# A change to a kernel

A Trainium2 kernel in raw Bass. Each change is traced through the code before it is run; then its result is given, and at the end why.

## The inputs

From the reference program:

~~~python
kernel_name = 'mk_flamingo_gated_d2_seqx_r8_682f0c'
~~~

The reference program's inputs, by name, type and shape:

~~~text
x: float32 [8, 128, 256]
ctx_2048: float32 [8, 128, 256]
g_xattn: float32 [2]
g_ffn: float32 [2]
L0_ffn_base_W: float32 [256, 256]
L0_ffn_router_W: float32 [32, 256]
L0_ffn_A: float32 [64, 256]
L0_ffn_B: float32 [256, 64]
L0_ffn_biases: float32 [64]
L1_xattn_ssm_kernel: float32 [16, 256]
L1_xattn_D: float32 [16]
L1_ffn_W1: float32 [8, 256, 512]
L1_ffn_b1: float32 [8, 512]
L1_ffn_W2: float32 [8, 512, 512]
L1_ffn_b2: float32 [8, 512]
L1_ffn_W3: float32 [8, 512, 256]
L1_ffn_b3: float32 [8, 256]
L1_ffn_Wg: float32 [256, 8]
L1_ffn_bg: float32 [8]
~~~

## The kernel

This version passes the check below. Parts that the changes do not touch are left out, as marked.

~~~python
from contextlib import ExitStack
import concourse.bass as bass
from concourse import mybir
F32 = mybir.dt.float32
F32R = mybir.dt.float32r
BF16 = mybir.dt.bfloat16
I32 = mybir.dt.int32
U32 = mybir.dt.uint32
ALU = mybir.AluOpType
ACT = mybir.ActivationFunctionType
AX = mybir.AxisListType
P = 128
EPS = 1e-5
MASKED = -1e30
TAKEN = -3e38
def flamingo_two_layers(nc, x, ctx_2048, ctx_t, ctx_t_rev, g_xattn, g_ffn, lora_w, lora_bt, lora_biases,
                        ssm_kernel, ssm_d, w1, w2, w3, b1, b2, b3, wg, bg, head_halves, out):
    NB, S, DM = x.shape
    assert S == P and DM == 2 * P
    NH, HD = 16, DM // 16
    G = 4
    NG = NH // G
    NR = lora_biases.shape[0]
    NRT = NR // 2
    TOP = 8
    CH = ssm_d.shape[0]
    CD = P // CH
    L = DM
    NE, _, HF = w1.shape
    KF = HF // P
    NT = (2 * NB * S - NE) // P + NE
    SCALING = 2
    OH = 32
    sorted_x = nc.dram_tensor("sorted_x", [NT * P, DM], F32, kind="Internal").ap()
    sorted_y = nc.dram_tensor("sorted_y", [NT * P, DM], F32, kind="Internal").ap()
    kernels = nc.dram_tensor("kernels", [CH, P - 1 + L], F32, kind="Internal").ap()
    with ExitStack() as ctx:
        def sb(name, shape, dt=F32):
            return ctx.enter_context(nc.sbuf_tensor(name, shape, dt))
        def sem(name):
            return ctx.enter_context(nc.semaphore(name))
        X = sb("X", [P, NB, DM])
        HN = sb("HN", [P, NB, DM])
# ... lines 44 to 46 left out
        raw2 = sb("raw2", [P, KF, HF])
        raw3 = sb("raw3", [P, KF, DM])
        ident = sb("ident", [P, P])
        identb = sb("identb", [P, P], BF16)
        anti = sb("anti", [P, P])
        causal = sb("causal", [P, G, P], BF16)
        before = sb("before", [P, P], BF16)
        ones = sb("ones", [P, P], BF16)
        halves = sb("halves", [P, 2])
        gates = sb("gates", [P, 4])
        tg = sb("tg", [P, 4])
        lbias = sb("lbias", [P, NR])
        bgb = sb("bgb", [P, NE])
        wg_sb = sb("wg_sb", [P, 2, NE])
        stats = sb("stats", [P, NB, 6])
        mv = sb("mv", [P, NB, 2])
        ve = sb("ve", [P, NB])
        rstd = sb("rstd", [P, NB])
        minus_half = sb("minus_half", [P, NB])
        zeros = sb("zeros", [P, 2048])
        gl = sb("gl", [P, NB, NE])
        gexp = sb("gexp", [P, NB, NE + 2])
        gsum = sb("gsum", [P, NB])
        grec = sb("grec", [P, NB])
        top8 = sb("top8", [P, NB, 8])
        tidx = sb("tidx", [P, NB, 8], U32)
        wtok = sb("wtok", [P, NB, 2])
        pace = sb("pace", [P, 1])
        gelu_table = sb("gelu_table", [P, 1])
        iota8 = sb("iota8", [P, NE], I32)
        iota_rows = sb("iota_rows", [P, NE], I32)
        iota_rowsf = sb("iota_rowsf", [P, NE])
        iotat = sb("iotat", [P, 32], I32)
        iotatf = sb("iotatf", [P, 32])
        hot = sb("hot", [P, 2, NB, NE])
        chosen = sb("chosen", [P, NB, NE], BF16)
        over = sb("over", [P, NE, NE])
# ... lines 84 to 105 left out
        HT = sb("HT", [P, NB, 2, P])
        with ExitStack() as room:
            def sa(name, shape, dt=F32):
                return room.enter_context(nc.sbuf_tensor(name, shape, dt))
            C = sa("C", [P, NB, DM])
            ct = [sa(f"ct{p}", [P, 2, P]) for p in range(2)]
            va = [sa(f"va{p}", [P, NH, OH]) for p in range(2)]
            xn = [sa(f"xn{p}", [P, DM]) for p in range(2)]
            qh = [[sa(f"qh{p}{o}", [P, 2, P]) for o in range(2)] for p in range(2)]
            pr = [sa(f"pr{p}", [P, G, P]) for p in range(2)]
            pt = [sa(f"pt{p}", [P, G, P]) for p in range(2)]
            rsum = sa("rsum", [P, NH])
            mx = sa("mx", [P, 2, G])
            os_ = sa("os", [P, NG, P])
            on = sa("on", [P, DM])
        s2h = sb("s2h", [P, 2, KF, HF], F32R)
        s2l = sb("s2l", [P, 2, KF, HF], F32R)
        with ExitStack() as room:
            def sl(name, shape, dt=F32):
                return room.enter_context(nc.sbuf_tensor(name, shape, dt))
            LW = sl("LW", [P, 2, NRT + NR + DM])
            LB = sl("LB", [NR, DM])
# ... lines 128 to 136 left out
        with ExitStack() as room:
            def sc_(name, shape, dt=F32):
                return room.enter_context(nc.sbuf_tensor(name, shape, dt))
            kp = sc_("kp", [CH, P - 1 + L])
            dcol = sc_("dcol", [CH, 1])
            CT = sc_("CT", [P, 2, NB, P])
            QT = sc_("QT", [P, 2, NB, P])
# ... lines 144 to 146 left out
            YO = sc_("YO", [P, 2, NB, P])
# ... lines 148 to 158 left out
        bank = [ctx.enter_context(nc.psum_tensor(f"bank{i}", [P, 512], F32)) for i in range(8)]
# ... lines 160 to 175 left out
        var_done = sem("var_done")
        rstd_done = sem("rstd_done")
        xn_done = sem("xn_done")
        q_turned = sem("q_turned")
        qh_done = sem("qh_done")
        va_done = sem("va_done")
        scores_done = sem("scores_done")
        max_done = sem("max_done")
        shifted = sem("shifted")
        out_step = sem("out_step")
        probs_done = sem("probs_done")
        p_turned = sem("p_turned")
        pt_done = sem("pt_done")
        pv_done = sem("pv_done")
        os_done = sem("os_done")
        o_turned = sem("o_turned")
        attn_done = sem("attn_done")
        stats_done = sem("stats_done")
        normed = sem("normed")
        h_turned = sem("h_turned")
        ht_done = sem("ht_done")
        routed = sem("routed")
        sig_done = sem("sig_done")
        gated = sem("gated")
        g_turned = sem("g_turned")
        mgt_done = sem("mgt_done")
        ffn_done = sem("ffn_done")
        x2_done = sem("x2_done")
        kv_done = sem("kv_done")
        conv_done = sem("conv_done")
        z_done = sem("z_done")
        yo_done = sem("yo_done")
        y_turned = sem("y_turned")
        x3_done = sem("x3_done")
        logits_done = sem("logits_done")
        gexp_done = sem("gexp_done")
        gshift_done = sem("gshift_done")
# ... lines 213 to 244 left out
        CREDIT = 8
# ... lines 246 to 251 left out
        def of(s, n):
            assert s.name in ringed
            return n + CREDIT
        def give_credit(eng, sems):
            for s in sems:
                eng.sem_inc(s, CREDIT)
        GROUPS = NB * NG
        def run_groups(eng, step):
            for t in range(-NG, NG):
                step(t, t % (2 * NG), t // NG)
            with eng.Fori(0, (NB - 2) // 2) as i:
                for q in range(NG, 3 * NG):
                    step(i * 2 * NG + q, q % (2 * NG), i * 2 + q // NG)
            for t in range(GROUPS - NG, GROUPS + NG + 1):
                step(t, t % (2 * NG), t // NG)
        def within(t, n):
            return not isinstance(t, int) or 0 <= t < n
        FULL = 1
        PAIRS = (NT - 4) // 2
        def run_steps(eng, step):
            for t in range(-4, FULL):
                step(t, t % 2, t // 2)
            with eng.Fori(0, PAIRS) as i:
                for q in range(FULL, FULL + 2):
                    step(i * 2 + q, q % 2, i + q // 2)
            for t in range(FULL + 2 * PAIRS, NT + 1):
                step(t, t % 2, t // 2)
        def exists(t):
            return not isinstance(t, int) or 0 <= t < NT
        block = ctx.enter_context(nc.Block())
        def to_all(ap, n):
            return bass.AP(ap.tensor, ap.offset, [[0, P], [1, n]])
        N_SMALL = 4
        FIRST = 2
        N_CLEAR = 2 * -(-NT * DM // 2048)
        @block.sync
        def _(sp):
            def context_turned(i, p):
                src = ctx_t[bass.ds(2 * i + p, 1), :, :].rearrange("o (c p) s -> p (o c) s", p=P)
                sp.dma_start(ct[p][:, :, :], src).then_inc(loaded_ct[p], 16)
            sp.dma_start(X[:, 0:FIRST, :], x[0:FIRST].rearrange("b p d -> p b d")).then_inc(loaded_x[0], 16)
            sp.dma_start(halves[:, :], head_halves).then_inc(loaded_scales, 16)
# ... lines 294 to 303 left out
            with sp.Fori(1, NB // 2) as i:
                for p in range(2):
                    sp.wait_ge(scores_done, of(scores_done, i * 2 * NG + (p * NG - NG)))
                    context_turned(i, p)
            sp.dma_start(LW[:, :, :], lora_w.rearrange("(c p) n -> p c n", p=P)).then_inc(loaded_lora, 16)
# ... lines 309 to 329 left out
            sp.wait_ge(scattered[0], 16 * NB)
            def step(t, par, half):
                if exists(t + 4):
                    sp.wait_ge(x_turned, of(x_turned, t + 3))
                    if isinstance(t, int) and t + 4 == 1:
                        sp.wait_ge(scattered[1], 16 * NB)
                    sp.dma_start(xg[par][:, :], sorted_x[bass.ts(t + 4, P), :]).then_inc(loaded_xg[par], 16)
                if exists(t - 1):
                    sp.wait_ge(y_done, of(y_done, t))
                    sp.dma_start(sorted_y[bass.ts(t - 1, P), :], yt[1 - par][:, :]).then_inc(stored_y[1 - par], 16)
# ... lines 340 to 347 left out
        def _(pool):
            give_credit(pool, by_pool)
            n_after = [0]
            def after(ins):
                n_after[0] += 1
                ins.then_inc(pool_step, 1)
                pool.wait_ge(pool_step, n_after[0])
            pool.memset(minus_half[:, :], -0.5)
# ... lines 356 to 373 left out
            norms = [0]
            def inverse_deviation(first, end):
                norms[0] += 1
                pool.wait_ge(var_done, norms[0])
                pool.tensor_tensor(rstd[:, first:end], ve[:, first:end], minus_half[:, first:end], ALU.pow).then_inc(rstd_done, 1)
            def inverse_deviations():
                inverse_deviation(0, NB // 2)
                inverse_deviation(NB // 2, NB)
# ... lines 382 to 391 left out
            def split(e, k):
                raw, high, low, loaded, done = parts[k]
                pool.wait_ge(loaded, (e + 1) * 16)
                pool.tensor_scalar(high[:, e % 2, :, :], raw[:, :, :], 1.0, 1.0, ALU.mult, ALU.mult).then_inc(done, 1)
                pool.wait_ge(done, 2 * e + 1)
                pool.tensor_tensor(low[:, e % 2, :, :], raw[:, :, :], high[:, e % 2, :, :].bitcast(F32),
                                   ALU.subtract).then_inc(done, 1)
                if e + 1 < NE:
                    pool.wait_ge(done, 2 * e + 2)
                    pool.dma_start(raw[:, :, :], (w1, w2, w3)[k][e + 1].rearrange("(c p) n -> p c n", p=P)).then_inc(loaded, 16)
            def values(i, p):
                pool.wait_ge(pv_done, of(pv_done, i * 2 * NG + (p * NG - NG)))
                pool.wait_ge(loaded_c, 16)
                src = C[:, bass.ds(2 * i + p, 1), :].rearrange("p o (h d) -> p (o h) d", d=HD)
                pool.tensor_copy(va[p][:, :, 0:HD], src).then_inc(va_done, 1)
            for p in range(2):
                values(0, p)
# ... lines 409 to 418 left out
            def products(i, p):
                pool.wait_ge(conv_done, of(conv_done, i * 4 + (2 * p - 2)))
                for c in range(2):
                    kk = CT[:, c, :, bass.ds((2 * i + p) * CD, CD)]
                    o = kv[p][:, c, :, :].rearrange("p b (i j) -> p b i j", j=CD)
                    shape = [P, NB, CD, CD]
                    pool.tensor_tensor(o, kk.unsqueeze(3).broadcast_to(shape), kk.unsqueeze(2).broadcast_to(shape),
                                       ALU.mult).then_inc(kv_done, 1)
            pool.wait_ge(loaded_ctx_rev, 16 * NB)
            for p in range(2):
# ... lines 429 to 439 left out
            for k in range(2):
                for b in range(NB):
                    pool.indirect_dma_start(out=sorted_x, out_offset=bass.IndirectOffsetOnAxis(ap=slots[:, k, b:b + 1], axis=0),
                                            in_=HN[:, b, :], in_offset=None).then_inc(scattered[k], 16)
            pool.wait_ge(plan_done, 1)
            for e in range(2, NE):
                last = pool.value_load(tiles_to_i[0:1, e - 2:e - 1], min_val=1, max_val=NT)
                for k, passed in enumerate((l1_done, l2_done, l3_done)):
                    pool.wait_ge(passed, of(passed, last))
                    pool.tensor_tensor(pace[:, :], onesr[:, 0:1], onesr[:, 0:1], ALU.mult)
                    split(e, k)
            def gather(k, dst, done):
                for b in range(NB):
                    pool.indirect_dma_start(out=dst[:, b, :], out_offset=None, in_=sorted_y,
                                            in_offset=bass.IndirectOffsetOnAxis(ap=slots[:, k, b:b + 1], axis=0)
                                            ).then_inc(done[b], 16)
            def tiles_stored(e):
                n = pool.value_load(tiles_to_i[0:1, e:e + 1], min_val=e + 1, max_val=NT)
                for p in range(2):
                    pool.wait_ge(stored_y[p], (n + 1 - p) // 2 * 16)
                    after(pool.tensor_tensor(pace[:, :], onesr[:, 0:1], onesr[:, 0:1], ALU.mult))
            tiles_stored(NE - 2)
            for k in range(2):
                pool.wait_ge(scattered[k], 16 * NB)
            gather(0, HN, [gathered_low] * NB)
            tiles_stored(NE - 1)
            gather(1, gy, gathered)
        @block.tensor
        def _(pe):
            give_credit(pe, by_pe)
            MASKS_AT_START = 6
            TQ, TO, SB, PTB, OB = bank[0], bank[1], bank[2:4], bank[4:6], bank[6:8]
            pe.wait_ge(consts, 1)
            def warm_up(n, o):
                for _ in range(n):
                    pe.matmul(o[:, :], ones[:, :], causal[:, :, :].rearrange("p g k -> p (g k)"), start=True, stop=True)
            warm_up(5, TO)
            def step(t, n, b):
                p, r = n // NG, n % NG
                if within(t, GROUPS):
                    if r == 0:
                        pe.wait_ge(loaded_ct[p], 16 * (b // 2 + 1) if isinstance(b, int) else b * 8 + (16 - 8 * p))
                        pe.wait_ge(qh_done, of(qh_done, b * 2 + 2))
                    pe.wait_ge(shifted, of(shifted, t - 1))
                    o = SB[n % 2]
                    for _ in range(MASKS_AT_START if isinstance(t, int) and t < NG else 1):
                        pe.matmul(o[:, :], identb[:, :], causal[:, :, :].rearrange("p g k -> p (g k)"), start=True, stop=False,
                                  skip_group_check=True)
                    for j in range(G):
                        c, odd = j // 2, j % 2
                        last = pe.matmul(o[:, j * P:(j + 1) * P], qh[p][odd][32 * r:32 * r + 32, c, :],
                                         ct[p][32 * r:32 * r + 32, c, :], start=False, stop=(j == G - 1), skip_group_check=True)
                    last.then_inc(scores_done, 1)
                if within(t - 2, GROUPS):
                    pe.wait_ge(probs_done, of(probs_done, t - 1))
                    pe.wait_ge(pt_done, of(pt_done, t - 3))
                    for j in range(G):
                        last = pe.transpose(PTB[n % 2][:, j * P:(j + 1) * P], pr[n % 2][:, j, :], ident[:, :])
                    last.then_inc(p_turned, 1)
                if within(t - 3, GROUPS):
                    m = (n - 3) % (2 * NG)
                    pm, rm = m // NG, m % NG
                    if rm == 0:
                        pe.wait_ge(va_done, of(va_done, b + 1))
                        pe.wait_ge(os_done, of(os_done, b - 1))
                    pe.wait_ge(pt_done, of(pt_done, t - 2))
                    for j in range(G):
                        h = 8 * (j // 2) + 2 * rm + j % 2
                        last = pe.matmul(OB[pm][32 * j:32 * j + 32, rm * P:(rm + 1) * P], va[pm][:, h, :], pt[m % 2][:, j, :],
                                         start=True, stop=True, skip_group_check=True)
                    last.then_inc(pv_done, 1)
                if r == 1 and within(b + 1, NB):
                    pe.wait_ge(xn_done, of(xn_done, b + 2))
                    pe.wait_ge(qh_done, of(qh_done, b * 2 + 2))
                    for c in range(2):
                        last = pe.transpose(TQ[:, c * P:(c + 1) * P], xn[1 - p][:, c * P:(c + 1) * P], ident[:, :])
                    last.then_inc(q_turned, 1)
                if r == 3 and within(b - 1, NB):
                    pe.wait_ge(os_done, of(os_done, b))
                    pe.wait_ge(attn_done, of(attn_done, b - 1))
                    for k in range(NG):
                        last = pe.transpose(TO[:, k * P:(k + 1) * P], os_[:, k, :], ident[:, :])
                    last.then_inc(o_turned, 1)
            run_groups(pe, step)
            pairs = [0]
            def turn_norm(banks, use=None):
                first = 2 * pairs[0]
                def use_pair(k):
                    if use:
                        pe.wait_ge(ht_done, first // 2 + k + 1)
                        use(2 * k)
                        use(2 * k + 1)
                for b in range(NB):
                    pe.wait_ge(normed, first + b + 1)
                    if b >= 4 and b % 2 == 0:
                        pe.wait_ge(ht_done, pairs[0] - 1)
                    for c in range(2):
                        last = pe.transpose(banks[(b // 2) % 2][:, (2 * (b % 2) + c) * P:(2 * (b % 2) + c + 1) * P],
                                            HN[:, b, c * P:(c + 1) * P], ident[:, :])
                    if b % 2:
                        pairs[0] += 1
                        last.then_inc(h_turned, 1)
                        if b > 1:
                            use_pair(b // 2 - 1)
                use_pair(NB // 2 - 1)
            warm_up(10, bank[4])
            pe.wait_ge(loaded_lora, 16)
            pe.wait_ge(loaded_small, 16 * N_SMALL)
            NW = NRT + NR
            turn_norm(bank[0:2])
            for b in range(NB):
                if b % 2 == 0:
                    pe.wait_ge(ht_done, b // 2 + 1)
                for c in range(2):
                    last = pe.matmul(bank[2 + b // 4][:, (b % 4) * P:(b % 4) * P + NW], HT[:, b, c, :], LW[:, c, 0:NW],
                                     start=(c == 0), stop=(c == 1), skip_group_check=True)
                if b % 4 == 3:
                    last.then_inc(routed, 1)
            pe.wait_ge(attn_done, of(attn_done, NB))
            for b in range(NB):
                o = bank[4 + b // 2][:, (b % 2) * DM:(b % 2 + 1) * DM]
                for c in range(2):
                    pe.matmul(o, HT[:, b, c, :], LW[:, c, NW:NW + DM], start=(b % 2 == 0 and c == 0), stop=False,
                              skip_group_check=True)
            for b in range(NB):
                pe.wait_ge(gated, b + 1)
# ... lines 566 to 568 left out
            for b in range(NB):
                o = bank[4 + b // 2][:, (b % 2) * DM:(b % 2 + 1) * DM]
                if b % 4 == 0:
                    pe.wait_ge(mgt_done, b // 4 + 1)
                last = pe.matmul(o, mgT[:, b, :], LB[:, :], start=False, stop=True, skip_group_check=True)
                if b % 2:
                    last.then_inc(ffn_done, 1)
            YB = bank[2:6]
            def convolve(i, p):
                pe.wait_ge(loaded_u[p], i * 16 + 16)
                for c in range(2):
# ... lines 580 to 584 left out
                    if c == 0:
                        last = pe.matmul(o, us[p][:, 0:P], rhs[:, 0, :], start=True, stop=True)
                    else:
                        pe.matmul(o, us[p][:, P:2 * P], rhs[:, 0, :], start=True, stop=False)
                        last = pe.matmul(o, us[p][:, 0:P], rhs[:, 1, :], start=False, stop=True)
                    last.then_inc(conv_done, 1)
            convolve(0, 0)
# ... lines 592 to 605 left out
            for b in range(NB):
                if b % 2 == 0:
                    pe.wait_ge(ht_done, 8 + b // 2 + 1)
                for c in range(2):
                    last = pe.matmul(bank[6][:, b * NE:(b + 1) * NE], HT[:, b, c, :], wg_sb[:, c, :],
                                     start=(c == 0), stop=(c == 1), skip_group_check=True)
            last.then_inc(logits_done, 1)
            pe.wait_ge(chosen_done, 1)
            pe.matmul(bank[7][:, 0:NB * NE], before[:, :], chosen[:, :, :].rearrange("p b e -> p (b e)"), start=True,
                      stop=False, skip_group_check=True)
            for b in range(NB - 1):
                for b2 in range(b + 1, NB):
                    pe.matmul(bank[7][:, b2 * NE:(b2 + 1) * NE], ones[:, :], chosen[:, b, :],
                              start=False, stop=(b == NB - 2), skip_group_check=True)
            for b in range(NB):
                last = pe.matmul(bank[4][:, 0:NE], ones[:, :], chosen[:, b, :], start=(b == 0), stop=(b == NB - 1))
            last.then_inc(counted, 1)
            pe.wait_ge(plan_done, 1)
            def experts(t):
                v = pe.value_load(step_e[0:1, bass.ds(t + 2, 1)], min_val=0, max_val=NE ** 3 - 1)
                return {-1: v % NE, 1: (v // NE) % NE, 2: v // (NE * NE)}
            def layer(e, k, o, high, low, w_high, w_low, n_k, done):
                pe.wait_ge(split_w[k], e * 2 + 2)
                for j in range(n_k):
                    for m, (a, w) in enumerate(((high, w_high), (high, w_low), (low, w_high))):
                        last = pe.matmul(o, a[:, j, :], w[:, bass.ds(e % 2, 1), j, :].rearrange("p o n -> p (o n)"),
                                         start=(j == 0 and m == 0), stop=(j == n_k - 1 and m == 2))
                last.then_inc(done, 1)
            def turn(o, src, n_k, done):
                for j in range(n_k):
                    last = pe.transpose(o[:, j * P:(j + 1) * P], src[:, j * P:(j + 1) * P], ident[:, :])
                last.then_inc(done, 1)
            def step(t, par, half):
                e = experts(t) if not isinstance(t, int) or t >= -2 else {}
                if exists(t - 1):
                    pe.wait_ge(h2h_done, of(h2h_done, t))
# ... lines 642 to 659 left out
                if exists(t + 3):
                    pe.wait_ge(loaded_xg[1 - par], 16 * (half + (par + 3) // 2 + 1))
                    pe.wait_ge(xl_done, of(xl_done, t + 3))
                    turn(bank[0], xg[1 - par], 2, x_turned)
# ... lines 664 to 670 left out
        def _(act):
# ... lines 672 to 674 left out
            def step(t, n, b):
                p, r = n // NG, n % NG
                if within(t - 2, GROUPS):
                    act.wait_ge(p_turned, of(p_turned, t - 1))
# ... lines 679 to 681 left out
                if r == 2 and within(b - 1, NB):
                    act.wait_ge(pv_done, of(pv_done, b * NG))
                    act.wait_ge(o_turned, of(o_turned, b - 1))
                    act.activation(os_[:, :, :], bank[6 + (1 - p)][:, :].rearrange("p (r s) -> p r s", r=NG),
                                   ACT.Copy).then_inc(os_done, 1)
                if within(t, GROUPS):
                    act.wait_ge(shifted, of(shifted, t + 1))
                    act.activation(pr[n % 2][:, :, :], pr[n % 2][:, :, :], ACT.Exp).then_inc(probs_done, 1)
                if r == 1 and within(b + 1, NB):
                    act.wait_ge(q_turned, of(q_turned, b + 2))
                    act.wait_ge(scores_done, of(scores_done, b * NG))
                    for odd in range(2):
                        act.activation(qh[1 - p][odd][:, :, :], bank[0][:, 0:DM].rearrange("p (c s) -> p c s", c=2), ACT.Copy,
                                       scale=halves[:, odd:odd + 1]).then_inc(qh_done, 1)
            run_groups(act, step)
            copied = [0]
            def copy_turned(banks, dst):
                for k in range(NB // 2):
                    copied[0] += 1
                    act.wait_ge(h_turned, copied[0])
                    act.activation(dst(k), banks[k % 2][:, :].rearrange("p (b c s) -> p b c s", b=2, c=2),
                                   ACT.Copy).then_inc(ht_done, 1)
            copy_turned(bank[0:2], lambda k: HT[:, 2 * k:2 * k + 2, :, :])
            for k in range(2):
                act.wait_ge(routed, k + 1)
                act.activation(sg[:, 4 * k:4 * k + 4, :], bank[2 + k][:, :].rearrange("p (b n) -> p b n", b=4)[:, :, 0:NRT],
                               ACT.Exp, scale=-1.0).then_inc(sig_done, 1)
            for k in range(2):
                act.wait_ge(g_turned, k + 1)
                act.activation(mgT[:, 4 * k:4 * k + 4, :], bank[k][0:NR, :].rearrange("p (b s) -> p b s", b=4),
                               ACT.Copy).then_inc(mgt_done, 1)
            copy_turned(bank[0:2], lambda k: QT[:, :, 2 * k:2 * k + 2, :].rearrange("p c b s -> p b c s"))
            act.wait_ge(x2_done, NB)
            act.dma_start(B2[:, :], to_all(b2, NE * HF)).then_inc(loaded_b2, 16)
            copy_turned(bank[4:6], lambda k: HT[:, 2 * k:2 * k + 2, :, :])
            act.wait_ge(gshift_done, 1)
            act.activation(gexp[:, :, :], gexp[:, :, :], ACT.Exp).then_inc(gexp_done, 1)
            act.activation(gelu_table[:, :], ones[:, 0:1], ACT.Gelu)
            def step(t, par, half):
                if exists(t):
                    act.wait_ge(a2_done, of(a2_done, t + 1))
                    act.activation(a2[par][:, :], a2[par][:, :], ACT.Gelu).then_inc(g2_done, 1)
                if exists(t + 1):
                    act.wait_ge(h1_turned, of(h1_turned, t + 2))
                    act.wait_ge(l2_done, of(l2_done, t + 1))
                    act.activation(h1h[:, :, :], bank[1][:, :].rearrange("p (k s) -> p k s", k=KF), ACT.Copy).then_inc(h1h_done, 1)
                if exists(t):
                    act.wait_ge(h2_turned, of(h2_turned, t + 1))
                    act.wait_ge(l3_done, of(l3_done, t))
                    act.activation(h2h[:, :, :], bank[2][:, :].rearrange("p (k s) -> p k s", k=KF), ACT.Copy).then_inc(h2h_done, 1)
                if exists(t + 2):
                    act.wait_ge(a1_done, of(a1_done, t + 3))
                    act.activation(a1[par][:, :], a1[par][:, :], ACT.Gelu).then_inc(g1_done, 1)
# ... lines 735 to 738 left out
                                   ACT.Copy).then_inc(xh_done, 1)
            run_steps(act, step)
        @block.vector
        def _(dve):
            give_credit(dve, by_dve)
            n_after = [0]
            def after(ins):
                n_after[0] += 1
                ins.then_inc(dve_step, 1)
                dve.wait_ge(dve_step, n_after[0])
            norms = [0]
            halves_of_batches = [range(0, NB // 2), range(NB // 2, NB)]
            def add_up(batches):
                for b in batches:
                    ins = dve.bn_aggr(mv[:, b, :], stats[:, b, :])
                after(ins)
                some = slice(batches[0], batches[-1] + 1)
                dve.tensor_scalar(ve[:, some], mv[:, some, 1], EPS, None, ALU.add).then_inc(var_done, 1)
            def norm(batches):
                norms[0] += 1
                dve.wait_ge(rstd_done, norms[0])
                for b in batches:
                    dve.tensor_scalar(HN[:, b, :], X[:, b, :], mv[:, b, 0:1], rstd[:, b:b + 1], ALU.subtract,
                                      ALU.mult).then_inc(normed, 1)
            def update_and_norm(update, updated):
                for batches in halves_of_batches:
                    for b in batches:
                        update(b)
                    dve.wait_ge(updated, batches[-1] + 1)
                    for b in batches:
                        ins = dve.bn_stats(stats[:, b, :], X[:, b, :])
                    after(ins)
                    add_up(batches)
                for batches in halves_of_batches:
                    norm(batches)
            def statistics(batches):
                for b in batches:
                    ins = dve.bn_stats(stats[:, b, :], X[:, b, :])
                after(ins)
            dve.wait_ge(loaded_x[0], 16)
            statistics(range(FIRST))
            add_up(range(FIRST))
            norms[0] = 1
            dve.wait_ge(rstd_done, norms[0])
            def step(t, n, b):
                p, r = n // NG, n % NG
                if r == 0 and within(b + 1, NB):
                    dve.wait_ge(q_turned, of(q_turned, b))
                    nb = b + 1
                    dve.tensor_scalar(xn[1 - p][:, :], X[:, bass.ds(nb, 1), :].rearrange("p o d -> p (o d)"),
                                      mv[:, bass.ds(nb, 1), 0:1].rearrange("p o d -> p (o d)"), rstd[:, bass.ds(nb, 1)],
                                      ALU.subtract, ALU.mult).then_inc(xn_done, 1)
                if within(t, GROUPS):
                    dve.wait_ge(scores_done, of(scores_done, t + 1))
                    sg_ = bank[2 + n % 2][:, :].rearrange("p (g k) -> p g k", g=G)
                    dve.tensor_reduce(mx[:, n % 2, :], sg_, AX.X, ALU.max).then_inc(max_done, 1)
                    dve.wait_ge(max_done, t + 1)
                    dve.wait_ge(p_turned, of(p_turned, t - 1))
                    dve.tensor_tensor(pr[n % 2][:, :, :], sg_, mx[:, n % 2, :].unsqueeze(2).broadcast_to([P, G, P]),
                                      ALU.subtract).then_inc(shifted, 1)
                if isinstance(t, int) and 0 <= t < NG - 1:
                    dve.wait_ge(loaded_x[1], 16)
                    statistics(range(FIRST + 2 * t, FIRST + 2 * t + 2))
                    if t == NG - 2:
                        add_up(range(FIRST, NB))
                if isinstance(t, int) and t == NG - 1:
                    norms[0] += 1
                    dve.wait_ge(rstd_done, norms[0])
                if r == 3 and within(b - 1, NB):
                    def then(k, ins):
                        ins.then_inc(out_step, 1)
                        dve.wait_ge(out_step, (b - 1) * 2 + k)
                    dve.wait_ge(o_turned, of(o_turned, b))
                    o = bank[1][:, :].rearrange("p (r c o d) -> p c r o d", r=NG, c=2, o=2)
                    then(1, dve.reciprocal(rsum[:, :].rearrange("p (c r o) -> p c r o", c=2, r=NG), o[:, :, :, :, HD]))
                    for c in range(2):
                        ins = dve.tensor_tensor(on[:, c * P:(c + 1) * P].rearrange("p (r o d) -> p r o d", r=NG, d=HD),
                                                o[:, c, :, :, 0:HD],
                                                rsum[:, c * 8:c * 8 + 8].rearrange("p (r o) -> p r o", r=NG).unsqueeze(3).broadcast_to([P, NG, 2, HD]),
                                                ALU.mult)
                    then(2, ins)
                    xb = X[:, bass.ds(b - 1, 1), :].rearrange("p o d -> p (o d)")
                    dve.scalar_tensor_tensor(out=xb, in0=on[:, :], scalar=tg[:, 0:1], in1=xb, op0=ALU.mult,
                                             op1=ALU.add).then_inc(attn_done, 1)
                    dve.wait_ge(attn_done, of(attn_done, b))
                    dve.bn_stats(stats[:, bass.ds(b - 1, 1), :].rearrange("p o d -> p (o d)"), xb).then_inc(stats_done, 1)
            run_groups(dve, step)
            after(dve.tensor_copy(iota_rowsf[:, :], iota_rows[:, :]))
            dve.tensor_scalar(iota_rowsf[:, 0:1], iota_rowsf[:, 0:1], 1.0, None, ALU.subtract)
            after(dve.tensor_copy(iotatf[:, :], iotat[:, :]))
            dve.wait_ge(attn_done, of(attn_done, NB))
            dve.wait_ge(stats_done, NB)
            for batches in halves_of_batches:
                add_up(batches)
            for batches in halves_of_batches:
                norm(batches)
            for k, batches in enumerate(halves_of_batches):
                some = slice(batches[0], batches[-1] + 1)
                dve.wait_ge(sig_done, k + 1)
                after(dve.tensor_scalar(sg[:, some, :], sg[:, some, :], 1.0, None, ALU.add))
                ins = dve.reciprocal(sg[:, some, :], sg[:, some, :])
            after(ins)
            shape = [P, NB, NRT, 2]
            after(dve.tensor_tensor(sc[:, :, :].rearrange("p b (n r) -> p b n r", r=2), sg[:, :, :].unsqueeze(3).broadcast_to(shape),
                                    lbias[:, :].rearrange("p (n r) -> p n r", r=2).unsqueeze(1).broadcast_to(shape), ALU.add))
            for b in range(NB):
                ins = dve.max(m8[:, b, :], sc[:, b, :])
            after(ins)
            dve.tensor_reduce(s8[:, :], m8[:, :, :], AX.X, ALU.add)
            for b in range(NB):
                ins = dve.match_replace(rep[:, b, :], m8[:, b, :], sc[:, b, :], TAKEN)
            after(ins)
            after(dve.reciprocal(r8[:, :], s8[:, :]))
            dve.tensor_scalar(r8[:, :], r8[:, :], float(TOP * SCALING), None, ALU.mult)
            after(dve.scalar_tensor_tensor(out=rep[:, :, :], in0=rep[:, :, :], scalar=TAKEN, in1=sc[:, :, :],
                                           op0=ALU.is_equal, op1=ALU.mult))
            for b in range(NB):
                mid = bank[2 + b // 4][:, (b % 4) * P + NRT:(b % 4) * P + NRT + NR]
                dve.scalar_tensor_tensor(out=mg[:, b, :], in0=rep[:, b, :], scalar=r8[:, b:b + 1], in1=mid,
                                         op0=ALU.mult, op1=ALU.mult).then_inc(gated, 1)
            def add_ffn(b):
                if b % 2 == 0:
                    dve.wait_ge(ffn_done, b // 2 + 1)
                dve.scalar_tensor_tensor(out=X[:, b, :], in0=bank[4 + b // 2][:, (b % 2) * DM:(b % 2 + 1) * DM],
                                         scalar=tg[:, 2:3], in1=X[:, b, :], op0=ALU.mult, op1=ALU.add).then_inc(x2_done, 1)
            update_and_norm(add_ffn, x2_done)
            dve.wait_ge(ht_done, 8)
# ... lines 866 to 868 left out
            def weigh(i, n):
                p, c = n // 2, n % 2
                cols = bass.ds((2 * i + p) * CD, CD)
                dve.wait_ge(conv_done, of(conv_done, i * 4 + (n + 1)))
                dve.wait_ge(dve_step, i * 4 + (first_sum + n - 3))
                dve.tensor_tensor(z_ij[n], bank[2 + n][:, :].rearrange("p (b i j) -> p b i j", b=NB, j=CD),
                                  QT[:, c, :, cols].unsqueeze(3).broadcast_to(by_ij), ALU.mult).then_inc(z_done, 1)
            def sum_up(i, n):
                p, c = n // 2, n % 2
                cols = bass.ds((2 * i + p) * CD, CD)
                dve.wait_ge(z_done, of(z_done, i * 4 + (n + 1)))
                dve.tensor_reduce(YO[:, c, :, cols], z_ij[n].rearrange("p b i j -> p b j i"), AX.X, ALU.add).then_inc(dve_step, 1)
# ... lines 881 to 893 left out
            def add_hyena(b):
                dve.wait_ge(y_turned, b + 1)
                dve.scalar_tensor_tensor(out=X[:, b, :], in0=bank[b % 4][:, 0:DM], scalar=tg[:, 1:2], in1=X[:, b, :],
                                         op0=ALU.mult, op1=ALU.add).then_inc(x3_done, 1)
            update_and_norm(add_hyena, x3_done)
            dve.wait_ge(logits_done, 1)
            by_e = [P, NB, NE]
            after(dve.tensor_tensor(gl[:, :, :], bank[6][:, 0:NB * NE].rearrange("p (b e) -> p b e", e=NE),
                                    bgb[:, :].unsqueeze(1).broadcast_to(by_e), ALU.add))
            for b in range(NB):
                ins = dve.max(top8[:, b, :], gl[:, b, :])
            after(ins)
            for b in range(NB):
                ins = dve.max_index(tidx[:, b, :], top8[:, b, :], gl[:, b, :])
            after(ins)
            by_ke = [P, 2, NB, NE]
            after(dve.tensor_tensor(hot[:, :, :, :], iota8[:, :].unsqueeze(1).unsqueeze(1).broadcast_to(by_ke),
                                    tidx[:, :, 0:2].rearrange("p b k -> p k b").unsqueeze(3).broadcast_to(by_ke), ALU.is_equal))
            dve.tensor_tensor(chosen[:, :, :], hot[:, 0, :, :], hot[:, 1, :, :], ALU.add).then_inc(chosen_done, 1)
            largest = top8[:, :, 0:1]
            dve.tensor_tensor(gexp[:, :, 0:NE], gl[:, :, :], largest.broadcast_to(by_e), ALU.subtract)
            dve.tensor_tensor(gexp[:, :, NE:NE + 2], top8[:, :, 0:2], largest.broadcast_to([P, NB, 2]),
                              ALU.subtract).then_inc(gshift_done, 1)
            dve.wait_ge(counted, 1)
            e_by_j = [P, NE, NE]
            after(dve.tensor_tensor(over[:, :, :], bank[4][:, 0:NE].unsqueeze(2).broadcast_to(e_by_j),
                                    iota_rowsf[:, :].unsqueeze(1).broadcast_to(e_by_j), ALU.is_gt))
            after(dve.tensor_reduce(tiles_of[:, :], over[:, :, :], AX.X, ALU.add))
            after(dve.tensor_tensor_scan(tiles_to[:, :], onesr[:, :], tiles_of[:, :], 0.0, ALU.mult, ALU.add))
            after(dve.tensor_tensor(first_tile[:, :], tiles_to[:, :], tiles_of[:, :], ALU.subtract))
            after(dve.scalar_tensor_tensor(out=slotf[:, :, :], in0=first_tile[:, :].unsqueeze(1).broadcast_to(by_e), scalar=float(P),
# ... lines 925 to 955 left out
            def bias_at(t, table, n):
                e = dve.value_load(et[0:1, bass.ds(t + 3, 1)], min_val=0, max_val=NE - 1)
                return table[:, bass.ds(e * n, n)]
            def low(dst, src, high_part, done):
                dve.tensor_tensor(dst, src, high_part.bitcast(F32), ALU.subtract).then_inc(done, 1)
            def add_lower(batches):
                dve.wait_ge(gathered_low, 16 * NB)
                for b in batches:
                    dve.scalar_tensor_tensor(out=X[:, b, :], in0=HN[:, b, :], scalar=wslot[:, 0, b:b + 1], in1=X[:, b, :],
                                             op0=ALU.mult, op1=ALU.add).then_inc(lower_added, 1)
            def step(t, par, half):
                if exists(t):
                    bias = bias_at(t, B2, HF)
                    dve.wait_ge(l2_done, of(l2_done, t + 1))
                    dve.wait_ge(h2_turned, of(h2_turned, t - 1))
                    dve.tensor_tensor(a2[par][:, :], bank[4][:, :], bias, ALU.add).then_inc(a2_done, 1)
                if exists(t - 1):
                    bias = bias_at(t - 1, B3, DM)
                    dve.wait_ge(l3_done, of(l3_done, t))
                    dve.wait_ge(stored_y[1 - par], 16 * (half + (par - 1) // 2))
                    dve.tensor_tensor(yt[1 - par][:, :], bank[5][:, 0:DM], bias, ALU.add).then_inc(y_done, 1)
                if isinstance(t, int) and t == NT - 1:
                    add_lower(halves_of_batches[0])
# ... lines 979 to 988 left out
                if exists(t + 2):
                    bias = bias_at(t + 2, B1, HF)
                    dve.wait_ge(l1_done, of(l1_done, t + 3))
                    dve.wait_ge(h1_turned, of(h1_turned, t + 1))
                    dve.tensor_tensor(a1[par][:, :], bank[3][:, :], bias, ALU.add).then_inc(a1_done, 1)
                if exists(t + 3):
                    dve.wait_ge(xh_done, of(xh_done, t + 4))
# ... lines 996 to 999 left out
            for b in range(NB):
                dve.wait_ge(gathered[b], 16)
                dve.scalar_tensor_tensor(out=X[:, b, :], in0=gy[:, b, :], scalar=wslot[:, 1, b:b + 1], in1=X[:, b, :],
                                         op0=ALU.mult, op1=ALU.add).then_inc(final_done, 1)
def kernel(**inputs):
    import numpy as np
# ... lines 1006 to 1038 left out
    for name, v in arrays.items():
        v = np.ascontiguousarray(v)
        feed[f"in_{name}"] = v
        args[name] = nc.dram_tensor(f"in_{name}", v.shape, mybir.dt.from_np(v.dtype), kind="ExternalInput").ap()
    result = nc.dram_tensor("result", a["x"].shape, mybir.dt.float32, kind="ExternalOutput").ap()
# ... lines 1044 to 1047 left out
~~~

## The check

Each version is built for the chip and then run in the instruction-level simulator with its race detector on. The run must end, and the outputs must be finite and agree with the reference within bounds. A version can fail by a data race, a semaphore race, a deadlock, NaN or inf, wrong values, a read of memory that it has not written, or a refusal by the build. The simulator fills memory that was never written with NaN and refuses most reads of bytes that still belong to an earlier tile.

## Change 1, to the kernel above

~~~diff
--- before.py
+++ after.py
@@ -485,10 +485,10 @@
                     for _ in range(MASKS_AT_START if isinstance(t, int) and t < NG else 1):
                         pe.matmul(o[:, :], identb[:, :], causal[:, :, :].rearrange("p g k -> p (g k)"), start=True, stop=False,
                                   skip_group_check=True)
+                    c, odd = r // 2, r % 2
                     for j in range(G):
-                        c, odd = j // 2, j % 2
-                        last = pe.matmul(o[:, j * P:(j + 1) * P], qh[p][odd][32 * r:32 * r + 32, c, :],
-                                         ct[p][32 * r:32 * r + 32, c, :], start=False, stop=(j == G - 1), skip_group_check=True)
+                        last = pe.matmul(o[:, j * P:(j + 1) * P], qh[p][odd][32 * j:32 * j + 32, c, :],
+                                         ct[p][32 * j:32 * j + 32, c, :], start=False, stop=(j == G - 1), skip_group_check=True)
                     last.then_inc(scores_done, 1)
                 if within(t - 2, GROUPS):
                     pe.wait_ge(probs_done, of(probs_done, t - 1))
@@ -504,7 +504,7 @@
                         pe.wait_ge(os_done, of(os_done, b - 1))
                     pe.wait_ge(pt_done, of(pt_done, t - 2))
                     for j in range(G):
-                        h = 8 * (j // 2) + 2 * rm + j % 2
+                        h = 8 * (rm // 2) + 2 * j + rm % 2
                         last = pe.matmul(OB[pm][32 * j:32 * j + 32, rm * P:(rm + 1) * P], va[pm][:, h, :], pt[m % 2][:, j, :],
                                          start=True, stop=True, skip_group_check=True)
                     last.then_inc(pv_done, 1)
@@ -809,12 +809,12 @@
                         ins.then_inc(out_step, 1)
                         dve.wait_ge(out_step, (b - 1) * 2 + k)
                     dve.wait_ge(o_turned, of(o_turned, b))
-                    o = bank[1][:, :].rearrange("p (r c o d) -> p c r o d", r=NG, c=2, o=2)
-                    then(1, dve.reciprocal(rsum[:, :].rearrange("p (c r o) -> p c r o", c=2, r=NG), o[:, :, :, :, HD]))
+                    o = bank[1][:, :].rearrange("p (c o j d) -> p c j o d", c=2, o=2, j=G)
+                    then(1, dve.reciprocal(rsum[:, :].rearrange("p (c j o) -> p c j o", c=2, j=G), o[:, :, :, :, HD]))
                     for c in range(2):
-                        ins = dve.tensor_tensor(on[:, c * P:(c + 1) * P].rearrange("p (r o d) -> p r o d", r=NG, d=HD),
+                        ins = dve.tensor_tensor(on[:, c * P:(c + 1) * P].rearrange("p (j o d) -> p j o d", j=G, d=HD),
                                                 o[:, c, :, :, 0:HD],
-                                                rsum[:, c * 8:c * 8 + 8].rearrange("p (r o) -> p r o", r=NG).unsqueeze(3).broadcast_to([P, NG, 2, HD]),
+                                                rsum[:, c * 8:c * 8 + 8].rearrange("p (j o) -> p j o", j=G).unsqueeze(3).broadcast_to([P, G, 2, HD]),
                                                 ALU.mult)
                     then(2, ins)
                     xb = X[:, bass.ds(b - 1, 1), :].rearrange("p o d -> p (o d)")
~~~

### Trace

1. The diff, hunk by hunk.
 - Hunk 1, tensor `step`, score matmuls: `c, odd` now come from `r`, and the partition slice of `qh` and `ct` comes from `j` (`32 * j`). Output is `SB[n % 2]`, bank 2 or 3, columns `j*P`. `scores_done` is untouched.
 - Hunk 2, value matmuls: `h = 8 * (rm // 2) + 2 * j + rm % 2`. It touches the index into `va[pm]`, with output in bank 6 or 7.
 - Hunk 3, vector `step`: the view of `bank[1]` becomes `(c o j d)`, and the views of `rsum` and `on` are renamed to `j` with `G` in place of `NG`. `out_step` is untouched.

2. Which head does each score block hold? Head h has HD = 16 rows from 16h in the 256 model rows, so its chunk is h // 8, its 32-row strip is (h % 8) // 2 and its half is h % 2.
 - Before, group r and block j read strip r, chunk j // 2, half j % 2, which is head 8*(j//2)+2r+j%2.
 - Now they read strip j, chunk r // 2, half r % 2, which is head 8*(r//2)+2j+r%2.
 - By hand: r=0 gives heads 0,2,4,6. r=1 gives 1,3,5,7. r=2 gives 8,10,12,14. r=3 gives 9,11,13,15. All 16 heads appear once.

3. Does the value side follow the same map? With m = (n - 3) % 8, rm = m % 4 is the r of the group whose probabilities are in `pt[m % 2]`. For t = 3, n = 3, m = 0, rm = 0, and h = 0,2,4,6, which matches step 2. For t = 6, n = 6, m = 3, rm = 3, and h = 9,11,13,15, which matches. In the last batch t = GROUPS + 2 gives m = 7, rm = 3, pm = 1, again 9,11,13,15. `va[pm]` holds all heads as `[P, NH, OH]`, since `values` copies all of `(h d)`, and the wait on `va_done` at `rm == 0` covers every head. The new index closes.

4. Does the denominator reach the right head? The output sits at partition 32j + d, columns rm*P + s. After `os_` and `pe.transpose(TO[:, k * P:(k + 1) * P], os_[:, k, :], ...)`, the column is 128*rm + 32*j + d. With rm = 2c + o that is 256c + 128o + 32j + d, which is `"p (c o j d)"` with c=2, o=2, j=4, d=32, in all 512. `rsum` is addressed 8c + 2j + o, the head number, and the multiply reads `c * 8:c * 8 + 8` as `(j o)`. `on` is addressed 128c + 32j + 16o + d, which is 16h + d. Example: c=1, j=3, o=0 reads column 352, writes 224, and head 14 begins at 224. The values are right.

5. Are the vector operands legal? The reciprocal takes [P,2,4,2] from PSUM and writes SBUF fp32. The multiply takes [P,4,2,16] with one PSUM input, `rsum` being in SBUF. NG and G are both 4, so all shapes agree. The dimension count is the same as before, and only the strides differ (j 32, o 128). `then(1, ...)` and `then(2, ...)` still separate the reciprocal, the multiply and the update. Nothing here fails.

6. Are `qh` and `ct` fully ready for the new slices? For r = 0 the reads now span partitions 0 to 127 of chunk 0, where before they covered partitions 0 to 31 of both chunks. The wait `qh_done >= b*2+2` covers both `odd` copies, each of which writes all partitions and both chunks. The `loaded_ct[p]` wait is the full DMA count of the tile. Overwriting is also guarded by whole groups: ACT waits `scores_done >= b*NG` before rewriting `qh[1 - p]`, which is after all four groups of the earlier batch. The SP wait on `scores_done` for `ct` likewise counts whole batches. These close.

7. How do the four score matmuls sit in the array? Each has K = 32 and M = 128.
 - Before, one group's four matmuls all began at partition 32r. For r = 1 they were all row tile 32, so consecutive writes to `SB[n % 2]` came from one row tile.
 - Now, for t = 0, the matmuls start at partitions 0, 32, 64 and 96. They write columns 0:128, 128:256, 256:384 and 384:512 of `bank[2]`, each on all 128 output partitions.

 The row tile follows the operand's start partition, so four different row tiles of one mode write one bank.

8. Does queue order on TensorE keep those writes apart? The Trainium skill's TensorE page (packing small matmuls) says that matmuls on different row groups run concurrently, starting about 4 ns apart, although they start and complete in program order. A moving operand of 128 columns streams for over 50 ns even when warm. The write of j = 1 therefore overlaps that of j = 0. Completion order does not separate writes that overlap in time.

9. Do disjoint columns rescue it? The Trainium skill's PSUM page states that different row tiles may not access the same PSUM bank at once and that software must synchronise them. It reports that two TensorE writes from different row tiles into one bank × quadrant raise the collision error, at four or more fp32 columns per matmul. Here there are 128 columns, and the bank and all four quadrants are shared. Disjoint columns of one bank do not separate them.

10. Is there a wait between them? Inside `for j in range(G)` there is only `last = pe.matmul(...)`, and the single increment `last.then_inc(scores_done, 1)` comes after the loop. The preceding wait `shifted >= t-1` orders this bank against the vector reader of step t-2 only. Nothing lies between j = 0 and j = 1.

11. Does another writer force order? The mask matmul into the same bank uses `identb[:, :]`, K = 128, so it occupies every row strip and shares rows with each score matmul. It comes before j = 0 only. Between j = 0 and j = 1 there is no full-array instruction. The same holds at t = 0, inside the `Fori` (r = 0..3 alike), and at t = GROUPS - 1.

12. Do the other small matmuls share this pattern? The value matmuls keep K = 128 with outputs at `32 * j:32 * j + 32`, so they are different column tiles of one bank on disjoint partitions, which the same page allows. The transposes use the full array and are unaffected.

13. Could values, NaN or a hang come first? Accumulation flags are unchanged: the mask matmul starts the whole bank and the scores use `start=False` on set bits. Semaphore counts are unchanged, so no deadlock or semaphore race arises. The slices at 0, 32, 64 and 96 are legal starts, the passing code having used them through r.

14. Weighing: the head permutation is consistent from scores to output, so wrong values are not expected from the algebra. The one fault is the unordered set of PSUM writes from four row tiles into bank 2 at the very first group, repeated in every group. It does not depend on scheduling between engines. The forecast is a PSUM bank conflict reported as a data race. The remaining doubt is whether the detector models row tiles.

Verdict before the run: it fails with a data race (chance of passing: 17 in 100).

### Result

The version failed with a data race.

~~~text
PsumBankConflict: PSUM bank conflict (core 0): PE WRITE(bank2) and the earlier PE WRITE(bank2) both use PSUM bank 2, partitions 0-31, and nothing orders them: the earlier instruction is PE instruction #14 and engine PE is only synchronized with PE instructions through #7. PSUM collision: two Tensor Engine matmuls from different row tiles (stationary operands at SBUF partitions 0 and 32, tiling mode 32x128) write the same PSUM bank quadrant (partitions 0-127 and 0-127) without ordering. The PE array runs different row tiles of one tiling mode concurrently; on trn2 this is NRT error 1004 (PSUM_COLLISION) at 4 or more fp32 columns per matmul and silently wrong sums at 1-2 columns.
Prior Instruction I-805 :  PE Matmult out=[dt.float32@bank2_set:[[512, 128], [1, 128]]] in=[dt.float32@ct0_set:[[256, 32], [1, 128]], dt.float32@qh00_set:[[256, 32], [1, 128]]] start_tensor_calc=False stop_tensor_calc=False tile_size=(32, 128) tile_position=(0, 0) 
Current Instruction I-806 :  PE Matmult out=[dt.float32@bank2_set+128:[[512, 128], [1, 128]]] in=[dt.float32@ct0_set+8192:[[256, 32], [1, 128]], dt.float32@qh00_set+8192:[[256, 32], [1, 128]]] start_tensor_calc=False stop_tensor_calc=False tile_size=(32, 128) tile_position=(32, 0) 
~~~

## Trying a fix

Step 10 found this: the message's I-805 and I-806 are j = 0 and j = 1, row tiles 0 and 32, both writing bank2. A repair must make each score matmul wait for its predecessor; a count of completed matmuls, indexed by t, supplies that.

~~~diff
--- before.py
+++ after.py
@@ -181,4 +181,5 @@
         va_done = sem("va_done")
         scores_done = sem("scores_done")
+        score_step = sem("score_step")
         max_done = sem("max_done")
         shifted = sem("shifted")
@@ -488,6 +489,10 @@
                     c, odd = r // 2, r % 2
                     for j in range(G):
+                        if j > 0:
+                            pe.wait_ge(score_step, t * (G - 1) + j)
                         last = pe.matmul(o[:, j * P:(j + 1) * P], qh[p][odd][32 * j:32 * j + 32, c, :],
                                          ct[p][32 * j:32 * j + 32, c, :], start=False, stop=(j == G - 1), skip_group_check=True)
+                        if j < G - 1:
+                            last.then_inc(score_step, 1)
                     last.then_inc(scores_done, 1)
                 if within(t - 2, GROUPS):
~~~

Each group adds three increments, so the wait before block j of group t needs 3t + j, which exactly the preceding matmul supplies; all three pairs become ordered. The fourth still raises scores_done, and the shifted wait orders reuse of the bank. Values follow the head map as traced. The remaining risks are the added semaphore and its computed counts inside Fori, for which max_done is a precedent without credit. Chance of passing: 86 in 100.

The patched version passed the check.

The patched version passes, so the counted waits order the row tiles and the head map agrees with the reference within bounds; it was not run on a chip. The patch cures the fault, keeps the whole change and gives up the overlap of one group's four score matmuls. "A repair must make each score matmul wait" is too strong: block 0 needs no such wait, and separate banks would also avoid the collision.

## Why change 1 failed

The deciding rule comes from the Trainium skill's PSUM page: TensorE writes from different row tiles may not meet in one PSUM bank, and software must order them. Before the change, `32 * r:32 * r + 32` kept all four blocks of a group in one row tile, and the `shifted` wait separated groups that reuse a bank. A chip would be harmed too: the page measured the collision at four or more fp32 columns per matmul.

The trace in hindsight. Steps 7 to 10 decided it: four row tiles, one bank, disjoint columns that do not help, and no wait between blocks. Step 11 ruled out the mask matmul as a separator.

The failing result settles the doubt in step 14 on whether the detector models row tiles. The patched version keeps the head permutation of steps 2 to 4, and its pass bears that map out from scores to output.

To carry over. When a change moves the operands of matmuls that use only part of the array's rows to other start partitions, check whether matmuls that nothing orders now write one PSUM bank from different row tiles. If they do, put a semaphore wait between them or give them separate banks. Disjoint columns and in-order completion do not separate them.
